# A change to a kernel

A Trainium2 kernel in raw Bass. Each change is traced through the code before it is run; then its result is given, and at the end why.

## The inputs

From the reference program:

~~~python
kernel_name = 'mk_vit_tower_d2_tok_img1024_r4_cc9b58'
~~~

The reference program's inputs, by name, type and shape:

~~~text
x: float32 [128, 3, 64, 64]
L0_tok_W: float32 [256, 768]
L0_tok_b: float32 [256]
L0_tok_pos_emb: float32 [16, 256]
L0_attn_W_attn: float32 [256, 768]
L0_attn_b_attn: float32 [768]
L0_attn_W_proj: float32 [256, 256]
L0_attn_b_proj: float32 [256]
L0_ffn_gate_w: float32 [8, 256]
L0_ffn_gate_b: float32 [8]
L0_ffn_w0: float32 [8, 512, 256]
L0_ffn_b0: float32 [8, 512]
L0_ffn_w1: float32 [8, 512, 256]
L0_ffn_b1: float32 [8, 512]
L0_ffn_w2: float32 [8, 256, 512]
L0_ffn_b2: float32 [8, 256]
L1_attn_W_qkv: float32 [256, 768]
L1_attn_b_qkv: float32 [768]
L1_attn_W_proj: float32 [256, 256]
L1_attn_b_proj: float32 [256]
L1_ffn_Wr: float32 [256, 9]
L1_ffn_Wg: float32 [9, 256, 704]
L1_ffn_Wu: float32 [9, 256, 704]
L1_ffn_Wd: float32 [9, 704, 256]
~~~

## The kernel

This version passes the check below. Parts that the changes do not touch are left out, as marked.

~~~python
from contextlib import ExitStack
import concourse.bass as bass
from concourse import mybir
F32 = mybir.dt.float32
BF16 = mybir.dt.bfloat16
I32 = mybir.dt.int32
U32 = mybir.dt.uint32
ALU = mybir.AluOpType
ACT = mybir.ActivationFunctionType
AX = mybir.AxisListType
P = 128
D = 256
KD = D // P
IMGS, NPATCH = 128, 16
TOK = IMGS * NPATCH
NT = TOK // P
IPT = P // NPATCH
NH, HD = 16, 16
HPC = P // HD
FEAT = 768
KF = FEAT // P
PAD = 48
WIN = HD + PAD
EPS = 1e-5
UNROLL = 4
LAG_RANK = 4
E = (8, 9)
# ... lines 28 to 31 left out
SLOT = 4352
# ... lines 33 to 44 left out
def tower(nc, a, tables, out):
    with ExitStack() as ctx:
        def sb(name, shape, dt=F32):
            return ctx.enter_context(nc.sbuf_tensor(name, shape, dt))
        def sem(name):
            return ctx.enter_context(nc.semaphore(name))
        def sem2(name):
            return [sem(f"{name}_{layer}") for layer in range(2)]
        experts = sb("experts", [P, 9 * SLOT])
        consts = sb("consts", [P, NCONST])
        w_qkv = sb("w_qkv", [P, KD, 3 * D])
        w_proj = sb("w_proj", [P, KD, D])
        bias_qk = sb("bias_qk", [P, 4])
        bias_v = sb("bias_v", [P, D])
        bias_proj = sb("bias_proj", [P, D])
        w_gate = sb("w_gate", [P, KD, 9])
# ... lines 61 to 67 stand in the diff
        k_sb = sb("k_sb", [P, KD, P + PAD])
        v_sb = sb("v_sb", [P, 2, D + PAD])
        spread = sb("spread", [P, 2 * 2 * IPT * P])
        qblk = spread[:, 0:2048].rearrange("p (u g n) -> p u g n", g=HPC, n=16)
        pblk = spread[:, 2048:4096].rearrange("p (g b n) -> p g b n", b=IPT, n=16)
        s_sb = sb("s_sb", [P, 2 * IPT, 16])
        p_sb = sb("p_sb", [P, 2 * IPT, 16])
        s_max = sb("s_max", [P, 2 * IPT])
        s_sum = sb("s_sum", [P, 2 * IPT])
        s_inv = sb("s_inv", [P, 2 * IPT])
# ... lines 78 to 84 stand in the diff
        rstd = sb("rstd", [P, 2])
        upper_bf = sb("upper_bf", [P, P], BF16)
        ones_bf = sb("ones_bf", [P, P], BF16)
        tok_id = sb("tok_id", [P, NT], I32)
# ... lines 89 to 92 left out
        gap = sb("gap", [P, 1])
        egap = sb("egap", [P, 1])
        wgt = sb("wgt", [P, 2])
        pick = sb("pick", [P, 2, 9])
        both_bf = sb("both_bf", [P, 9], BF16)
# ... lines 98 to 123 left out
        def const(name):
            at, n = CONSTS[name]
            return consts[:, at:at + n]
# ... lines 127 to 130 left out
        bias_tok = tail[:, KF * D + 2 * FEAT + D:KF * D + 2 * FEAT + 2 * D]
        by_expert = experts[:, :].rearrange("p (e n) -> p e n", n=SLOT)
        bank = [ctx.enter_context(nc.psum_tensor(f"bank{i}", [P, 512], F32)) for i in range(4)]
        pair45 = ctx.enter_context(nc.psum_tensor("bank45", [P, 2, 512], F32))
        pair67 = ctx.enter_context(nc.psum_tensor("bank67", [P, 2, 512], F32))
        ps_tok, ps_v = bank[0][:, 0:D], bank[0][:, D:2 * D]
# ... lines 137 to 143 stand in the diff
        ps_aT = [bank[0], bank[1]]
        ps_y, ps_gT = bank[2], bank[3]
        consts_in = sem("consts_in")
        small_in = sem2("small_in")
# ... lines 148 to 152 left out
        h_in = [sem(f"h_in_{s}") for s in range(UNROLL)]
        experts_in = sem2("experts_in")
        dummies_in = sem("dummies_in")
        tok_mm = sem("tok_mm")
        h_ready = sem2("h_ready")
# ... lines 158 to 164 stand in the diff
        qblk_ready = sem2("qblk_ready")
        v_mm, v_ready = sem2("v_mm"), sem2("v_ready")
        sc_mm, sm_step, exp_ready, p_ready = sem2("sc_mm"), sem2("sm_step"), sem2("exp_ready"), sem2("p_ready")
        pT_mm, pblk_ready = sem2("pT_mm"), sem2("pblk_ready")
        o_mm, o_ready = sem2("o_mm"), sem2("o_ready")
        oT_mm, oT_ready = sem2("oT_mm"), sem2("oT_ready")
        proj_mm, h2_ready = sem2("proj_mm"), sem2("h2_ready")
# ... lines 172 to 178 stand in the diff
        tt_step, tt_sum = sem2("tt_step"), sem2("tt_sum")
        count_zero, act_pad, w_pad = sem("count_zero"), sem("act_pad"), sem("w_pad")
        waited = sem("waited")
        places_in = [[sem(f"places_in_{layer}_{s}") for s in ("0", "1", "2", "rest")] for layer in range(2)]
        idx_g_ready, gather_in = sem2("idx_g_ready"), sem2("gather_in")
        gT_mm, gT_ready = sem2("gT_mm"), sem2("gT_ready")
# ... lines 185 to 190 left out
        SMALL = 6 * 16
        LN_STEPS = 4
        SM_STEPS = 6
        RT_STEPS = 14
        BLK = HPC
        TT_STEPS = 11
        W_DMAS = (4 * E[0] * 16, 4 * E[1] * 16)
        RESID = [tables["resid"], out]
        NORMED = [tables["normed0"], tables["normed1"]]
# ... lines 200 to 209 left out
        def live(i, lag):
            return not isinstance(i, int) or 0 <= i - lag < NT
        def wait_turn(engine, semaphores, i, d, lag):
            n = len(semaphores)
            at = d - lag
            if live(i, lag):
                if isinstance(i, int):
                    engine.wait_ge(semaphores[at % n], 16 * ((i - lag) // n + 1))
                else:
                    engine.wait_ge(semaphores[at % n], (i - d) * (16 // n) + 16 * (at // n + 1))
        def wait(engine, semaphore, value):
            if not isinstance(value, int) or value > 0:
# ... lines 222 to 227 stand in the diff
            sp.dma_start(consts[:], a["consts"]).then_inc(consts_in, N_CONST)
            sp.dma_start(w_tok, a["w_tok"]).then_inc(tokw_in, 16)
            sp.dma_start(pos, a["pos"]).then_inc(tokw_in, 16)
            sp.dma_start(bias_tok, a["b_tok"].partition_broadcast(P)).then_inc(tokw_in, 16)
            def small(layer):
                sp.dma_start(w_qkv[:], a[f"w_qkv{layer}"]).then_inc(small_in[layer], 16)
# ... lines 234 to 240 left out
            def attention(layer):
                def step(i, d):
                    if layer == 0 and live(i, 0):
                        wait(sp, tok_mm, i - 1)
                        sp.dma_start(patch[:, d % 2], a["patches"][bass.ts(i, P), :].rearrange("p (k n) -> p k n", k=KF)).then_inc(patch_in[d % 2], 16)
                        if isinstance(i, int) and i == 1:
                            small(0)
                            for table, n in ((0, E[0]), (1, E[1])):
                                sp.dma_start(TABLE[table], a[f"empty{table}"]).then_inc(dummies_in, 16)
                            for rows in (RESID[0], NORMED[0], NORMED[1], RESID[1]):
                                sp.dma_start(rows[DUMMY:ROWS, :], a["zeros"]).then_inc(dummies_in, 16)
                    if layer == 1 and live(i, 0):
                        wait_turn(sp, h2_out[1], i, d, 4)
# ... lines 254 to 264 stand in the diff
                sp.wait_ge(entry_out[layer], 32 * NT)
                if layer == 1:
                    sp.wait_ge(idx_s_ready[0], NTILE[0])
                    sp.wait_ge(y_ready[0], NTILE[0])
                def load(j, done):
                    row = sp.value_load(tile_row[0:1, bass.ds(j, 1)], min_val=0, max_val=(E[layer] + 1) * TOK - P)
                    sp.dma_start(places[:, bass.ds(j, 1), :], TABLE[layer][bass.ds(row, P), :].rearrange("p (o n) -> p o n", o=1)).then_inc(done, 16)
                for j in range(3):
                    load(j, places_in[layer][j])
                with sp.Fori(3, NTILE[layer]) as j:
                    load(j, places_in[layer][3])
# ... lines 276 to 282 stand in the diff
            for stored in h2_out[1]:
                sp.wait_ge(stored, 16 * NT // UNROLL)
            sp.wait_ge(dummies_in, 6 * 16)
            sp.wait_ge(added[1], 16 * NTILE[1])
        @block.gpsimd
        def _(pool):
            nc.gpsimd.memset(k_sb[:, :, P:P + PAD], 0.0).then_inc(pad_done, 1)
            nc.gpsimd.memset(v_sb[:, :, D:D + PAD], 0.0).then_inc(pad_done, 1)
            pool.wait_ge(consts_in, N_CONST)
            nc.gpsimd.tensor_copy(upper_bf[:], const("upper")).then_inc(cast_done, 1)
            nc.gpsimd.tensor_copy(ones_bf[:], const("ones")).then_inc(cast_done, 1)
            nc.gpsimd.tensor_copy(tok_id[:], const("tokid")).then_inc(cast_done, 1)
            pool.wait_ge(tokw_in, 48)
# ... lines 296 to 327 stand in the diff
                for stored in xln2_out[layer] + h2_out[layer]:
                    pool.wait_ge(stored, 16 * NT // (2 if stored in xln2_out[layer] else UNROLL))
                def gather(j):
                    if isinstance(j, int):
# ... lines 332 to 341 left out
                def add(j):
# ... lines 343 to 367 left out
        def _(act_e):
            def load_experts(layer):
                for e in range(E[layer]):
                    slot = by_expert[:, e]
                    at = 0
                    for name, n in ((("w_up0", 1024), ("w_gate_h0", 1024), ("w_down0", 1024)) if layer == 0 else
                                    (("w_gate_h1", 1408), ("w_up1", 1408))):
                        act_e.dma_start(slot[:, at:at + n], a[name][e]).then_inc(experts_in[layer], 16)
                        at += n
                    if layer == 0:
                        act_e.dma_start(slot[:, at:at + 1280], a["b_exp"][e:e + 1, :].partition_broadcast(P)).then_inc(experts_in[0], 16)
                    else:
# ... lines 380 to 400 stand in the diff
                        else:
                            wait(act_e, rope_done, 2 * i)
# ... lines 403 to 426 stand in the diff
                hid = HID[layer]
                gv = gated[:, 0:hid] if layer == 0 else gated[:, 0:hid].rearrange("p (s n) -> p s n", s=2)
                def gate(j):
                    wait(act_e, act_ready[layer], j)
                    if layer == 0:
                        act_e.wait_ge(gbias_ready[0], j + 1)
# ... lines 433 to 436 left out
                def turned(j):
# ... lines 438 to 450 left out
            act_e.wait_ge(y_mm[0], NTILE[0])
            act_e.wait_ge(yb_ready[0], NTILE[0])
            load_experts(1)
            attention(1)
# ... lines 455 to 471 stand in the diff
                for c in range(2):
                    dve.wait_ge(sc_mm[layer], 2 * t + c + 1)
                    nc.vector.scalar_tensor_tensor(
                        s_sb[:, c * IPT:(c + 1) * IPT], ps_sc[:, c].rearrange("p (b w) -> p b w", w=WIN)[:, :, 0:16], float(HD) ** -0.5,
                        mask[:, c:c + 1, :].to_broadcast([P, IPT, 16]), ALU.mult, ALU.add).then_inc(step_sem, 1)
                dve.wait_ge(step_sem, s + 2)
# ... lines 478 to 483 stand in the diff
                nc.vector.reciprocal(s_inv[:], s_sum[:]).then_inc(step_sem, 1)
                dve.wait_ge(step_sem, s + 6)
                wait(dve, pT_mm[layer], t)
                nc.vector.tensor_tensor(p_sb[:], s_sb[:], s_inv[:].unsqueeze(2).to_broadcast([P, 16, 16]), ALU.mult).then_inc(p_ready[layer], 1)
            def route(layer, t):
                e = E[layer]
                s = RT_STEPS * t
                st = rt_step[layer]
                dve.wait_ge(route_mm[layer], t + 1)
                if layer == 0:
                    nc.vector.tensor_tensor(logits[:, 0:e], ps_route[:, 0:e], bias_gate[:], ALU.add).then_inc(st, 1)
                else:
                    nc.vector.tensor_copy(logits[:, 0:e], ps_route[:, 0:e]).then_inc(st, 1)
                dve.wait_ge(st, s + 1)
                apart(dve)
                nc.vector.max(top[:], logits[:, 0:e]).then_inc(st, 1)
                dve.wait_ge(st, s + 2)
                apart(dve)
                nc.vector.max_index(top_i[:], top[:], logits[:, 0:e]).then_inc(st, 1)
                nc.vector.tensor_tensor(gap[:], top[:, 1:2], top[:, 0:1], ALU.subtract).then_inc(st, 1)
                dve.wait_ge(st, s + 4)
                nc.vector.tensor_copy(top_f[:], top_i[:, 0:2]).then_inc(st, 1)
                dve.wait_ge(st, s + 5)
                for c in range(2):
# ... lines 508 to 527 stand in the diff
                    nc.vector.tensor_tensor_reduce(prod[:, 0:e], pick[:, c, 0:e], place[:, 0:e], 1.0, 0.0, ALU.mult, ALU.add,
                                                   slot_f[:, c:c + 1]).then_inc(slot_step[layer], 1)
                    dve.wait_ge(slot_step[layer], 3 * t + c + 1)
                nc.vector.tensor_copy(slot_i[:, slot], slot_f[:]).then_inc(slot_step[layer], 1)
                dve.wait_ge(slot_step[layer], 3 * t + 3)
                nc.vector.tensor_copy(entry[:, slot, :, 1].bitcast(F32), wgt[:]).then_inc(wgt_in[layer], 1)
# ... lines 534 to 591 stand in the diff
                dve.wait_ge(slot_step[layer], 3 * NT)
                cnt = count[0:1, 0:e]
                row = lambda name, m: const(name)[0:1, 0:m]
                nc.vector.tensor_tensor(tt_n[:, 0:e], cnt.unsqueeze(2).to_broadcast([1, e, 16]), row("steps", 16).unsqueeze(1).to_broadcast([1, e, 16]), ALU.is_gt).then_inc(st, 1)
# ... lines 596 to 616 left out
            def moe(layer):
# ... lines 618 to 643 left out
                def turned(j):
# ... lines 645 to 659 left out
                with dve.Fori(1, n - 1) as j:
                    hidden(j, expert_of(j))
                    turned(j + 1)
                    weighted(j - 1, expert_of(j - 1))
                hidden(n - 1, expert_of(n - 1))
                weighted(n - 2, expert_of(n - 2))
                weighted(n - 1, expert_of(n - 1))
# ... lines 667 to 676 stand in the diff
                tile_table(layer)
                moe(layer)
        @block.tensor
# ... lines 680 to 685 stand in the diff
                            pe.wait_ge(patch_in[d % 2], 16 * (i // 2 + 1))
                        else:
                            pe.wait_ge(patch_in[d % 2], (i - d) * 8 + 16 * (d // 2 + 1))
                        wait(pe, v_ready[0], i)
# ... lines 690 to 774 stand in the diff
                chunks = HPAD[layer] // P
                parts = 1 if layer == 0 else 2
                width = hid // parts
                at_g, at_u, at_d = (KD * hid, 0, 2 * KD * hid) if layer == 0 else (0, KD * hid, 2 * KD * hid)
                def expert_of(j):
                    return pe.value_load(tile_exp[0:1, bass.ds(j, 1)], min_val=0, max_val=E[layer] - 1)
                def turn_in(j):
                    pe.wait_ge(gather_in[layer], 16 * j + 16)
                    wait(pe, gT_ready[layer], j)
                    for c in range(KD):
                        mm = nc.tensor.transpose(ps_gT[:, c * P:(c + 1) * P], xg[:, c * P:(c + 1) * P], ident)
                    mm.then_inc(gT_mm[layer], 1)
                def into(ps, at, e, done):
                    for s in range(parts):
                        for k in range(KD):
                            mm = nc.tensor.matmul(ps[:, s, 0:width], xgT[:, k],
# ... lines 791 to 800 left out
                def turn_act(j):
                    pe.wait_ge(act_ready[layer], j + 1)
                    wait(pe, aT_ready[layer], parts * j)
                    for c in range(chunks):
                        mm = nc.tensor.transpose(ps_aT[c // 4][:, (c % 4) * P:(c % 4 + 1) * P], act[:, c * P:(c + 1) * P], ident)
                    mm.then_inc(aT_mm[layer], 1)
                def down(j, e):
                    pe.wait_ge(aT_ready[layer], parts * (j + 1))
                    wait(pe, yb_ready[0] if layer == 0 else y_ready[1], j)
                    for k in range(chunks):
                        mm = nc.tensor.matmul(ps_y[:, 0:D], actT[:, k], experts[:, bass.ds(e * SLOT + at_d + k * D, D)],
# ... lines 812 to 819 left out
                first = expert_of(0)
# ... lines 821 to 837 left out
            pe.wait_ge(consts_in, N_CONST)
# ... lines 839 to 848 stand in the diff
    p = np.arange(P)
# ... lines 850 to 877 left out
def kernel(**inputs):
# ... lines 879 to 906 left out
    for layer, w, b in ((0, "L0_attn_W_attn", "L0_attn_b_attn"), (1, "L1_attn_W_qkv", "L1_attn_b_qkv")):
# ... lines 908 to 912 left out
    for layer in range(2):
# ... lines 914 to 922 left out
    tables = {
        "resid": nc.dram_tensor("resid", (ROWS, D), F32, kind="Internal").ap(),
        "normed0": nc.dram_tensor("normed0", (ROWS, D), F32, kind="Internal").ap(),
        "normed1": nc.dram_tensor("normed1", (ROWS, D), F32, kind="Internal").ap(),
# ... lines 927 to 933 left out
~~~

## The check

Each version is built for the chip and then run in the instruction-level simulator with its race detector on. The run must end, and the outputs must be finite and agree with the reference within bounds. A version can fail by a data race, a semaphore race, a deadlock, NaN or inf, wrong values, a read of memory that it has not written, or a refusal by the build. The simulator fills memory that was never written with NaN and refuses most reads of bytes that still belong to an earlier tile.

## Change 1, to the kernel above

~~~diff
--- before.py
+++ after.py
@@ -61,7 +61,8 @@
         bias_gate = sb("bias_gate", [P, 8])
         h = sb("h", [P, UNROLL, D])
         xln = sb("xln", [P, D])
-        xlnT = sb("xlnT", [P, KD, P])
+        turned = sb("turned", [P, 2, KD, P])
+        xlnT, xln2T = turned[:, 0], turned[:, 1]
         qk_raw = sb("qk_raw", [P, 4, P])
         rot = sb("rot", [P, 4, P])
         q_sb = sb("q_sb", [P, KD, P])
@@ -78,7 +79,6 @@
         o_sb = sb("o_sb", [P, D])
         oT = sb("oT", [P, KD, P])
         xln2 = sb("xln2", [P, 2, D])
-        xln2T = sb("xln2T", [P, KD, P])
         stats = sb("stats", [P, 2, 6])
         moments = sb("moments", [P, 2, 2])
         var_eps = sb("var_eps", [P, 2])
@@ -137,7 +137,7 @@
         ps_xT, ps_x2T = bank[1][:, 0:D], bank[1][:, D:2 * D]
         ps_qk, ps_swap = bank[2], bank[3]
         ps_sc = pair45[:, :, :]
-        ps_pT, ps_proj = pair45[:, 0, 0:D], pair45[:, 1, 0:D]
+        ps_pT, ps_proj = bank[3][:, D:2 * D], pair45[:, 1, 0:D]
         ps_o = pair67[:, :, :]
         ps_oT, ps_route, ps_rank = pair67[:, 0, 0:D], pair67[:, 1, 0:9], bank[3][:, 0:32]
         ps_g, ps_u = pair45, pair67
@@ -158,7 +158,7 @@
         hb_ready = sem2("hb_ready")
         ln_step = sem2("ln_step")
         rstd_ready, rstd2_ready = sem2("rstd_ready"), sem2("rstd2_ready")
-        xT_mm, xT_ready = sem2("xT_mm"), sem2("xT_ready")
+        turned_mm, turned_ready = sem2("turned_mm"), sem2("turned_ready")
         qk_mm, qk_ready = sem2("qk_mm"), sem2("qk_ready")
         swap_mm, cos_ready, rot_ready = sem("swap_mm"), sem("cos_ready"), sem("rot_ready")
         rope_done = sem("rope_done")
@@ -172,7 +172,6 @@
         ln2_step = sem2("ln2_step")
         h2_out = [[sem(f"h2_out_{layer}_{s}") for s in range(UNROLL)] for layer in range(2)]
         xln2_out = [[sem(f"xln2_out_{layer}_{s}") for s in range(2)] for layer in range(2)]
-        x2T_mm, x2T_ready = sem2("x2T_mm"), sem2("x2T_ready")
         route_mm, rt_step, egap_ready = sem2("route_mm"), sem2("rt_step"), sem2("egap_ready")
         rank_mm, entry_ready, entry_out = sem2("rank_mm"), sem2("entry_ready"), sem2("entry_out")
         slot_step, wgt_in = sem2("slot_step"), sem2("wgt_in")
@@ -222,6 +221,10 @@
                 engine.wait_ge(semaphore, value)
         def apart(engine):
             engine.sem_inc(waited, 1)
+        def in_heads(x, part):
+            return x[:, 2 * part:2 * part + 2].rearrange("p c (b n) -> p (c b) n", n=NPATCH)
+        def rotary(name):
+            return const(name).unsqueeze(1).to_broadcast([P, KD * IPT, NPATCH])
         block = ctx.enter_context(nc.Block())
         @block.sync
         def _(sp):
@@ -254,11 +257,11 @@
                         apart(sp)
                         wait(sp, ln2_step[1], LN_STEPS * (i - 3))
                         sp.dma_start(h[:, d], RESID[0][bass.ts(i, P), :]).then_inc(h_in[d], 16)
-                    if live(i, 2):
-                        wait(sp, h2_ready[layer], i - 1)
-                        sp.dma_start(RESID[layer][bass.ts(i - 2, P), :], h[:, (d - 2) % UNROLL]).then_inc(h2_out[layer][(d - 2) % UNROLL], 16)
-                        wait(sp, ln2_step[layer], LN_STEPS * (i - 1))
-                        sp.dma_start(NORMED[layer][bass.ts(i - 2, P), :], xln2[:, d % 2]).then_inc(xln2_out[layer][d % 2], 16)
+                    if live(i, 3):
+                        wait(sp, h2_ready[layer], i - 2)
+                        sp.dma_start(RESID[layer][bass.ts(i - 3, P), :], h[:, (d - 3) % UNROLL]).then_inc(h2_out[layer][(d - 3) % UNROLL], 16)
+                        wait(sp, ln2_step[layer], LN_STEPS * (i - 2))
+                        sp.dma_start(NORMED[layer][bass.ts(i - 3, P), :], xln2[:, (d - 3) % 2]).then_inc(xln2_out[layer][(d - 3) % 2], 16)
                 steps(sp, step)
             def moe(layer):
                 sp.wait_ge(tt_step[layer], TT_STEPS)
@@ -276,7 +279,7 @@
             attention(0)
             moe(0)
             sp.wait_ge(added[0], 16 * NTILE[0])
-            sp.wait_ge(oT_mm[0], NT)
+            sp.wait_ge(proj_mm[0], NT)
             small(1)
             attention(1)
             moe(1)
@@ -296,32 +299,28 @@
             nc.gpsimd.tensor_tensor(pos, pos, bias_tok, ALU.add).then_inc(pos_done, 1)
             def attention(layer):
                 def step(i, d):
+                    if live(i, 3):
+                        wait(pool, ln2_step[layer], LN_STEPS * (i - 3) + 3)
+                        nc.gpsimd.tensor_tensor(rstd[:, 1:2], var_eps[:, 1:2], const("nhalf"), ALU.pow).then_inc(rstd2_ready[layer], 1)
                     if live(i, 0):
                         wait(pool, ln_step[layer], LN_STEPS * i + 3)
                         nc.gpsimd.tensor_tensor(rstd[:, 0:1], var_eps[:, 0:1], const("nhalf"), ALU.pow).then_inc(rstd_ready[layer], 1)
-                        if layer == 0:
-                            if isinstance(i, int) and i == 0:
-                                pool.wait_ge(small_in[0], SMALL + 16)
-                        elif isinstance(i, int) and i == 0:
-                            pool.wait_ge(small_in[1], SMALL)
+                        if isinstance(i, int) and i == 0:
+                            pool.wait_ge(small_in[layer], SMALL + 16 * (1 - layer))
                         wait(pool, ln_step[layer], LN_STEPS * (i + 1))
                         nc.gpsimd.tensor_tensor(h[:, d], h[:, d], bias_proj[:], ALU.add).then_inc(hb_ready[layer], 1)
-                        if layer == 1:
-                            wait(pool, qk_ready[1], 4 * (i + 1))
-                            wait(pool, swap_mm, i + 1)
-                            raw = qk_raw[:].rearrange("p c (b n) -> p (c b) n", n=NPATCH)
-                            nc.gpsimd.tensor_tensor(raw, raw, const("cos").unsqueeze(1).to_broadcast([P, 4 * IPT, NPATCH]), ALU.mult).then_inc(cos_ready, 1)
-                    if live(i, 2):
-                        wait(pool, ln2_step[layer], LN_STEPS * (i - 2) + 3)
-                        nc.gpsimd.tensor_tensor(rstd[:, 1:2], var_eps[:, 1:2], const("nhalf"), ALU.pow).then_inc(rstd2_ready[layer], 1)
                     if live(i, 4):
+                        wait(pool, entry_out[layer], 32 * (i - 4))
                         wait(pool, entry_ready[layer], i - 3)
                         for c in range(2):
                             apart(pool)
                             nc.gpsimd.indirect_dma_start(
                                 out=TABLE[layer], out_offset=bass.IndirectOffsetOnAxis(slot_i[:, d, c:c + 1], 0),
                                 in_=entry[:, d, c], in_offset=None).then_inc(entry_out[layer], 16)
-                        pool.wait_ge(entry_out[layer], 32 * (i - 3))
+                    if layer == 1 and live(i, 0):
+                        for part in range(2):
+                            wait(pool, qk_ready[1], 4 * i + 2 * part + 2)
+                            nc.gpsimd.tensor_tensor(in_heads(rot, part), in_heads(qk_raw, part), rotary("cos"), ALU.mult).then_inc(cos_ready, 1)
                 steps(pool, step)
             def moe(layer):
                 n = NTILE[layer]
@@ -380,21 +379,26 @@
                         act_e.dma_start(slot[:, at:at + 1280].rearrange("p (k n) -> p k n", n=D), a["w_down1"][e, 0:640, :].rearrange("(k p) n -> p k n", p=P)).then_inc(experts_in[1], 16)
                         act_e.dma_start(slot[0:64, at + 1280:at + 1536], a["w_down1"][e, 640:704, :]).then_inc(experts_in[1], 16)
             def attention(layer):
+                def take_heads(t, s):
+                    wait(act_e, o_mm[layer], 2 * t + s + 1)
+                    nc.scalar.activation(o_sb[:, s * P:(s + 1) * P].rearrange("p (g n) -> p g n", n=HD),
+                                         ps_o[:, s].rearrange("p (g w) -> p g w", w=WIN)[:, :, 0:HD], ACT.Copy).then_inc(o_ready[layer], 1)
                 def step(i, d):
-                    if live(i, 0):
-                        wait(act_e, xT_mm[layer], i + 1)
-                        wait(act_e, v_mm[layer], i)
-                        nc.scalar.activation(xlnT[:].rearrange("p c n -> p (c n)"), ps_xT, ACT.Copy).then_inc(xT_ready[layer], 1)
+                    if live(i, 0) or live(i, 3):
+                        wait(act_e, turned_mm[layer], i + 1)
+                        if live(i, 0):
+                            wait(act_e, v_mm[layer], i)
+                        if live(i, 3):
+                            wait(act_e, route_mm[layer], i - 3)
+                        lo, hi = 0 if live(i, 0) else 1, 2 if live(i, 3) else 1
+                        nc.scalar.activation(turned[:, lo:hi].rearrange("p s c n -> p (s c n)"), bank[1][:, lo * D:hi * D], ACT.Copy).then_inc(turned_ready[layer], 1)
                     if live(i, 1):
                         wait(act_e, sm_step[layer], SM_STEPS * (i - 1) + 4)
                         nc.scalar.activation(s_sb[:], s_sb[:], ACT.Exp).then_inc(exp_ready[layer], 1)
                     if live(i, 2):
-                        wait(act_e, o_mm[layer], i - 1)
                         wait(act_e, oT_mm[layer], i - 2)
-                        nc.scalar.activation(o_sb[:].rearrange("p (s g n) -> p s g n", s=2, n=HD),
-                                             ps_o.rearrange("p s (g w) -> p s g w", w=WIN)[:, :, :, 0:HD], ACT.Copy).then_inc(o_ready[layer], 1)
+                        take_heads(i - 2, 0)
                     if live(i, 0):
-                        wait(act_e, qk_mm[layer], i + 1)
                         if layer == 0:
                             wait(act_e, qblk_ready[0], BLK * i)
                             wait(act_e, sc_mm[0], 2 * i)
@@ -403,24 +407,24 @@
                         if isinstance(i, int) and i == 0:
                             act_e.wait_ge(small_in[layer], SMALL + 16 * (1 - layer))
                             act_e.wait_ge(pad_done, 2)
+                        wait(act_e, qk_mm[layer], i + 1)
                         for c in range(4):
                             to = qk_raw[:, c] if layer else (q_sb[:, c] if c < 2 else k_sb[:, c - 2, 0:P])
                             nc.scalar.activation(to, ps_qk[:, c * P:(c + 1) * P], ACT.Identity, bias=bias_qk[:, c:c + 1]).then_inc(qk_ready[layer], 1)
+                    if live(i, 3):
+                        wait(act_e, rt_step[layer], RT_STEPS * (i - 3) + 4)
+                        wait(act_e, rt_step[layer], RT_STEPS * (i - 4) + 13)
+                        nc.scalar.activation(egap[:], gap[:], ACT.Exp).then_inc(egap_ready[layer], 1)
                     if live(i, 2):
+                        take_heads(i - 2, 1)
                         wait(act_e, oT_mm[layer], i - 1)
                         wait(act_e, proj_mm[layer], i - 2)
                         nc.scalar.activation(oT[:].rearrange("p c n -> p (c n)"), ps_oT, ACT.Copy).then_inc(oT_ready[layer], 1)
                     if live(i, 1):
                         wait(act_e, pT_mm[layer], i)
-                        wait(act_e, o_mm[layer], i - 1)
+                        wait(act_e, o_mm[layer], 2 * (i - 1))
                         for b in range(IPT):
                             nc.scalar.activation(pblk[:, :, b], ps_pT.rearrange("p (g n) -> p g n", n=16), ACT.Copy, scale=const("block")[:, b:b + 1]).then_inc(pblk_ready[layer], 1)
-                    if live(i, 3):
-                        wait(act_e, x2T_mm[layer], i - 2)
-                        wait(act_e, route_mm[layer], i - 3)
-                        nc.scalar.activation(xln2T[:].rearrange("p c n -> p (c n)"), ps_x2T, ACT.Copy).then_inc(x2T_ready[layer], 1)
-                        wait(act_e, rt_step[layer], RT_STEPS * (i - 3) + 4)
-                        nc.scalar.activation(egap[:], gap[:], ACT.Exp).then_inc(egap_ready[layer], 1)
                 steps(act_e, step)
             def moe(layer):
                 n = NTILE[layer]
@@ -455,17 +459,20 @@
             moe(1)
         @block.vector
         def _(dve):
-            def layer_norm(x, to, slot, semaphore, inverse, i):
-                s = LN_STEPS * i
-                nc.vector.bn_stats(stats[:, slot], x).then_inc(semaphore, 1)
-                dve.wait_ge(semaphore, s + 1)
-                apart(dve)
-                nc.vector.bn_aggr(moments[:, slot], stats[:, slot]).then_inc(semaphore, 1)
-                dve.wait_ge(semaphore, s + 2)
-                nc.vector.tensor_scalar(var_eps[:, slot:slot + 1], moments[:, slot, 1:2], EPS, None, ALU.add).then_inc(semaphore, 1)
-                dve.wait_ge(inverse, i + 1)
-                nc.vector.tensor_scalar(to, x, moments[:, slot, 0:1], rstd[:, slot:slot + 1], ALU.subtract, ALU.mult).then_inc(semaphore, 1)
-            def softmax(layer, t):
+            def layer_norms(*norms):
+                for x, to, slot, done, inverse, i in norms:
+                    nc.vector.bn_stats(stats[:, slot], x).then_inc(done, 1)
+                for x, to, slot, done, inverse, i in norms:
+                    dve.wait_ge(done, LN_STEPS * i + 1)
+                    apart(dve)
+                    nc.vector.bn_aggr(moments[:, slot], stats[:, slot]).then_inc(done, 1)
+                for x, to, slot, done, inverse, i in norms:
+                    dve.wait_ge(done, LN_STEPS * i + 2)
+                    nc.vector.tensor_scalar(var_eps[:, slot:slot + 1], moments[:, slot, 1:2], EPS, None, ALU.add).then_inc(done, 1)
+                for x, to, slot, done, inverse, i in norms:
+                    dve.wait_ge(inverse, i + 1)
+                    nc.vector.tensor_scalar(to, x, moments[:, slot, 0:1], rstd[:, slot:slot + 1], ALU.subtract, ALU.mult).then_inc(done, 1)
+            def softmax(layer, t, meanwhile):
                 s = SM_STEPS * t
                 step_sem = sm_step[layer]
                 mask = const(f"mask{layer}").rearrange("p (c k) -> p c k", c=2)
@@ -478,6 +485,7 @@
                 nc.vector.tensor_reduce(s_max[:], s_sb[:], AX.X, ALU.max).then_inc(step_sem, 1)
                 dve.wait_ge(step_sem, s + 3)
                 nc.vector.tensor_tensor(s_sb[:], s_sb[:], s_max[:].unsqueeze(2).to_broadcast([P, 16, 16]), ALU.subtract).then_inc(step_sem, 1)
+                meanwhile()
                 dve.wait_ge(exp_ready[layer], t + 1)
                 nc.vector.tensor_reduce(s_sum[:], s_sb[:], AX.X, ALU.add).then_inc(step_sem, 1)
                 dve.wait_ge(step_sem, s + 5)
@@ -508,20 +516,20 @@
                     nc.vector.tensor_scalar(pick[:, c, 0:e], const("eidx")[:, 0:e], top_f[:, c:c + 1], None, ALU.is_equal).then_inc(st, 1)
                 dve.wait_ge(st, s + 7)
                 nc.vector.tensor_tensor(both_bf[:, 0:e], pick[:, 0, 0:e], pick[:, 1, 0:e], ALU.add).then_inc(st, 1)
-                dve.wait_ge(egap_ready[layer], t + 1)
-                nc.vector.tensor_scalar(wgt[:, 1:2], egap[:], 1.0, None, ALU.add).then_inc(st, 1)
-                dve.wait_ge(st, s + 9)
-                nc.vector.reciprocal(wgt[:, 0:1], wgt[:, 1:2]).then_inc(st, 1)
-                dve.wait_ge(st, s + 10)
-                nc.vector.tensor_tensor(wgt[:, 1:2], wgt[:, 0:1], egap[:], ALU.mult).then_inc(st, 1)
             def entries(layer, t, slot):
                 e = E[layer]
                 s = RT_STEPS * t
                 st = rt_step[layer]
+                dve.wait_ge(egap_ready[layer], t + 1)
+                nc.vector.tensor_scalar(wgt[:, 1:2], egap[:], 1.0, None, ALU.add).then_inc(st, 1)
                 dve.wait_ge(rank_mm[layer], t + 1)
                 nc.vector.tensor_tensor(place[:, 0:e], ps_rank[:, 0:e], count[:, 0:e], ALU.add).then_inc(st, 1)
-                dve.wait_ge(st, s + 12)
+                dve.wait_ge(st, s + 9)
+                nc.vector.reciprocal(wgt[:, 0:1], wgt[:, 1:2]).then_inc(st, 1)
+                dve.wait_ge(st, s + 10)
                 nc.vector.tensor_tensor(count[:, 0:e], count[:, 0:e], ps_rank[:, 16:16 + e], ALU.add).then_inc(st, 1)
+                dve.wait_ge(st, s + 11)
+                nc.vector.tensor_tensor(wgt[:, 1:2], wgt[:, 0:1], egap[:], ALU.mult).then_inc(st, 1)
                 nc.vector.tensor_tensor(place[:, 0:e], place[:, 0:e], const("eoff")[:, 0:e], ALU.add).then_inc(st, 1)
                 dve.wait_ge(st, s + 14)
                 for c in range(2):
@@ -534,58 +542,65 @@
                 dve.wait_ge(wgt_in[layer], t + 1)
                 nc.vector.tensor_copy(entry[:, slot, :, 0], tok_id[:, bass.ds(t, 1)].to_broadcast([P, 2])).then_inc(entry_ready[layer], 1)
             def attention(layer):
+                def spread_queries(i):
+                    wait(dve, sc_mm[layer], 2 * i)
+                    for g in range(HPC):
+                        nc.vector.tensor_scalar(qblk[:, :, g], q_sb[:].rearrange("p c (b n) -> p (c b) n", n=16), const("block")[:, g:g + 1], None, ALU.mult).then_inc(qblk_ready[layer], 1)
                 def step(i, d):
+                    second, first = [], []
+                    if live(i, 3):
+                        wait(dve, proj_mm[layer], i - 2)
+                        wait(dve, hb_ready[layer], i - 2)
+                        hh = h[:, (d - 3) % UNROLL]
+                        nc.vector.tensor_tensor(hh, ps_proj, hh, ALU.add).then_inc(h2_ready[layer], 1)
+                        wait(dve, h2_ready[layer], i - 2)
+                        wait_turn(dve, xln2_out[layer], i, d, 5)
+                        wait(dve, turned_mm[layer], i - 1)
+                        second = [(hh, xln2[:, (d - 3) % 2], 1, ln2_step[layer], rstd2_ready[layer], i - 3)]
                     if live(i, 0):
+                        first = [(h[:, d], xln[:], 0, ln_step[layer], rstd_ready[layer], i)]
                         if layer == 0:
+                            if second:
+                                layer_norms(*second)
+                                second = []
                             wait(dve, tok_mm, i + 1)
                             wait_turn(dve, h2_out[0], i, d, 4)
                             wait(dve, ln2_step[0], LN_STEPS * (i - 3))
                             nc.vector.tensor_tensor(h[:, d], ps_tok, pos, ALU.add).then_inc(h_ready[0], 1)
                             dve.wait_ge(h_ready[0], i + 1)
+                        elif isinstance(i, int):
+                            dve.wait_ge(h_in[d], 16 * (i // UNROLL + 1))
                         else:
-                            if isinstance(i, int):
-                                dve.wait_ge(h_in[d], 16 * (i // UNROLL + 1))
-                            else:
-                                dve.wait_ge(h_in[d], (i - d) * (16 // UNROLL) + 16)
-                        wait(dve, xT_mm[layer], i)
-                        layer_norm(h[:, d], xln[:], 0, ln_step[layer], rstd_ready[layer], i)
-                    if live(i, 4):
+                            dve.wait_ge(h_in[d], (i - d) * (16 // UNROLL) + 16)
+                        wait(dve, turned_mm[layer], i)
+                    layer_norms(*second, *first)
+                    if live(i, 1):
+                        softmax(layer, i - 1, lambda: entries(layer, i - 4, d) if live(i, 4) else None)
+                    elif live(i, 4):
                         entries(layer, i - 4, d)
-                    if live(i, 1):
-                        softmax(layer, i - 1)
+                    if live(i, 3):
+                        route(layer, i - 3)
                     if live(i, 0) and layer == 0:
                         wait(dve, qk_ready[0], 4 * i + 2)
-                        wait(dve, sc_mm[layer], 2 * i)
-                        for g in range(HPC):
-                            nc.vector.tensor_scalar(qblk[:, :, g], q_sb[:].rearrange("p c (b n) -> p (c b) n", n=16), const("block")[:, g:g + 1], None, ALU.mult).then_inc(qblk_ready[0], 1)
+                        spread_queries(i)
+                    if live(i, 0) and layer == 1:
+                        for part in range(2):
+                            wait(dve, cos_ready, 2 * i + part + 1)
+                            wait(dve, swap_mm, 2 * i + part + 1)
+                            nc.vector.tensor_tensor(in_heads(qk_raw, part), ps_swap[:, part * D:(part + 1) * D].rearrange("p (b n) -> p b n", n=NPATCH),
+                                                    rotary("sin"), ALU.mult).then_inc(rot_ready, 1)
+                            wait(dve, rot_ready, 2 * i + part + 1)
+                            wait(dve, sc_mm[1], 2 * i)
+                            to = q_sb[:] if part == 0 else k_sb[:, :, 0:P]
+                            nc.vector.tensor_tensor(to, rot[:, 2 * part:2 * part + 2], qk_raw[:, 2 * part:2 * part + 2], ALU.add).then_inc(rope_done, 1)
+                        wait(dve, rope_done, 2 * i + 1)
+                        spread_queries(i)
                     if live(i, 0):
+                        if isinstance(i, int) and i == 0:
+                            dve.wait_ge(small_in[layer], SMALL + 16 * (1 - layer))
                         wait(dve, v_mm[layer], i + 1)
+                        wait(dve, o_mm[layer], 2 * (i - 1))
                         nc.vector.tensor_tensor(v_sb[:, d % 2, 0:D], ps_v, bias_v[:], ALU.add).then_inc(v_ready[layer], 1)
-                    if live(i, 0) and layer == 1:
-                        wait(dve, swap_mm, i + 1)
-                        rotv = rot[:].rearrange("p c (b n) -> p (c b) n", n=NPATCH)
-                        nc.vector.tensor_tensor(rotv, ps_swap[:].rearrange("p (b n) -> p b n", n=NPATCH),
-                                                const("sin").unsqueeze(1).to_broadcast([P, 4 * IPT, NPATCH]), ALU.mult).then_inc(rot_ready, 1)
-                        wait(dve, rot_ready, i + 1)
-                        wait(dve, cos_ready, i + 1)
-                        wait(dve, sc_mm[1], 2 * i)
-                        nc.vector.tensor_tensor(q_sb[:], rot[:, 0:2], qk_raw[:, 0:2], ALU.add).then_inc(rope_done, 1)
-                        nc.vector.tensor_tensor(k_sb[:, :, 0:P], rot[:, 2:4], qk_raw[:, 2:4], ALU.add).then_inc(rope_done, 1)
-                        wait(dve, rope_done, 2 * i + 2)
-                        wait(dve, sc_mm[layer], 2 * i)
-                        for g in range(HPC):
-                            nc.vector.tensor_scalar(qblk[:, :, g], q_sb[:].rearrange("p c (b n) -> p (c b) n", n=16), const("block")[:, g:g + 1], None, ALU.mult).then_inc(qblk_ready[1], 1)
-                    if live(i, 2):
-                        wait(dve, proj_mm[layer], i - 1)
-                        wait(dve, hb_ready[layer], i - 1)
-                        hh = h[:, (d - 2) % UNROLL]
-                        nc.vector.tensor_tensor(hh, ps_proj, hh, ALU.add).then_inc(h2_ready[layer], 1)
-                        wait(dve, h2_ready[layer], i - 1)
-                        wait_turn(dve, xln2_out[layer], i, d, 4)
-                        wait(dve, x2T_mm[layer], i - 3)
-                        layer_norm(hh, xln2[:, d % 2], 1, ln2_step[layer], rstd2_ready[layer], i - 2)
-                    if live(i, 3):
-                        route(layer, i - 3)
                 steps(dve, step)
             def tile_table(layer):
                 e, n, st = E[layer], NTILE[layer], tt_step[layer]
@@ -667,10 +682,7 @@
             dve.wait_ge(consts_in, N_CONST)
             dve.wait_ge(cast_done, 3)
             dve.wait_ge(pos_done, 1)
-            dve.wait_ge(small_in[0], SMALL + 16)
             for layer in range(2):
-                if layer == 1:
-                    dve.wait_ge(small_in[1], SMALL)
                 nc.vector.memset(count[:], 0.0).then_inc(count_zero, 1)
                 dve.wait_ge(count_zero, layer + 1)
                 attention(layer)
@@ -680,6 +692,12 @@
         def _(pe):
             ident = const("ident")
             def attention(layer):
+                def attend(lo, hi, d):
+                    for g in range(lo, hi):
+                        mm = nc.tensor.matmul(ps_o[:, g // 8, (g % 8) * WIN:(g % 8 + 1) * WIN],
+                                              pblk[:, g].rearrange("p b n -> p (b n)"),
+                                              v_sb[:, d % 2, g * HD:g * HD + WIN], start=True, stop=True)
+                    return mm
                 def step(i, d):
                     if layer == 0 and live(i, 0):
                         if isinstance(i, int):
@@ -690,85 +708,98 @@
                         for k in range(KF):
                             mm = nc.tensor.matmul(ps_tok, patch[:, d % 2, k], w_tok[:, k], start=k == 0, stop=k == KF - 1)
                         mm.then_inc(tok_mm, 1)
-                    if live(i, 4):
-                        e = E[layer]
-                        wait(pe, rt_step[layer], RT_STEPS * (i - 4) + 8)
-                        if layer == 1:
-                            wait(pe, rot_ready, min(i, NT) if isinstance(i, int) else i)
-                        nc.tensor.matmul(ps_rank[:, 0:e], upper_bf[:], both_bf[:, 0:e], start=True, stop=True)
-                        mm = nc.tensor.matmul(ps_rank[:, 16:16 + e], ones_bf[:], both_bf[:, 0:e], start=True, stop=True)
-                        mm.then_inc(rank_mm[layer], 1)
                     if live(i, 1):
                         wait(pe, qblk_ready[layer], BLK * i)
                         wait(pe, qk_ready[layer], 4 * i)
                         if layer == 1:
                             wait(pe, rope_done, 2 * i)
-                        wait(pe, pblk_ready[layer], BLK * (i - 1))
-                        wait(pe, h2_ready[layer], i - 2)
                         for c in range(KD):
+                            if c == 1:
+                                wait(pe, h2_ready[layer], i - 2)
                             for b in range(IPT):
                                 mm = nc.tensor.matmul(ps_sc[:, c, b * WIN:(b + 1) * WIN], qblk[:, c * IPT + b].rearrange("p g n -> p (g n)"),
                                                       k_sb[:, c, b * 16:b * 16 + WIN], start=True, stop=True)
                             mm.then_inc(sc_mm[layer], 1)
-                    if live(i, 0):
-                        wait(pe, ln_step[layer], LN_STEPS * (i + 1))
-                        wait(pe, x2T_ready[layer], i - 3)
-                        for c in range(KD):
-                            mm = nc.tensor.transpose(ps_xT[:, c * P:(c + 1) * P], xln[:, c * P:(c + 1) * P], ident)
-                        mm.then_inc(xT_mm[layer], 1)
+                    if live(i, 4):
+                        e = E[layer]
+                        wait(pe, rt_step[layer], RT_STEPS * (i - 4) + 8)
+                        wait(pe, pblk_ready[layer], BLK * min(i - 1, NT) if isinstance(i, int) else BLK * (i - 1))
+                        if layer == 1:
+                            wait(pe, rot_ready, 2 * min(i, NT) if isinstance(i, int) else 2 * i)
+                        nc.tensor.matmul(ps_rank[:, 0:e], upper_bf[:], both_bf[:, 0:e], start=True, stop=True)
+                        mm = nc.tensor.matmul(ps_rank[:, 16:16 + e], ones_bf[:], both_bf[:, 0:e], start=True, stop=True)
+                        mm.then_inc(rank_mm[layer], 1)
+                    if live(i, 0) or live(i, 3):
+                        wait(pe, turned_ready[layer], i)
+                        if live(i, 0):
+                            wait(pe, ln_step[layer], LN_STEPS * (i + 1))
+                            for c in range(KD):
+                                mm = nc.tensor.transpose(ps_xT[:, c * P:(c + 1) * P], xln[:, c * P:(c + 1) * P], ident)
+                        if live(i, 3):
+                            wait(pe, ln2_step[layer], LN_STEPS * (i - 2))
+                            for c in range(KD):
+                                mm = nc.tensor.transpose(ps_x2T[:, c * P:(c + 1) * P], xln2[:, (d - 3) % 2, c * P:(c + 1) * P], ident)
+                        mm.then_inc(turned_mm[layer], 1)
                     if live(i, 2):
                         wait(pe, pblk_ready[layer], BLK * (i - 1))
                         wait(pe, v_ready[layer], i - 1)
                         wait(pe, oT_ready[layer], i - 2)
-                        wait(pe, rt_step[layer], RT_STEPS * (i - 4) + 1)
-                        for g in range(NH):
-                            mm = nc.tensor.matmul(ps_o[:, g // 8, (g % 8) * WIN:(g % 8 + 1) * WIN],
-                                                  pblk[:, g].rearrange("p b n -> p (b n)"),
-                                                  v_sb[:, d % 2, g * HD:g * HD + WIN], start=True, stop=True)
-                        mm.then_inc(o_mm[layer], 1)
+                        attend(0, 8, d).then_inc(o_mm[layer], 1)
+                    if live(i, 3):
+                        wait(pe, turned_ready[layer], i + 1)
+                        wait(pe, o_ready[layer], 2 * (i - 2))
+                        e = E[layer]
+                        for k in range(KD):
+                            mm = nc.tensor.matmul(ps_route[:, 0:e], xln2T[:, k], w_gate[:, k, 0:e], start=k == 0, stop=k == KD - 1)
+                        mm.then_inc(route_mm[layer], 1)
                     if live(i, 0):
-                        wait(pe, xT_ready[layer], i + 1)
+                        if isinstance(i, int) and i == 0:
+                            pe.wait_ge(small_in[layer], SMALL + 16 * (1 - layer))
+                        wait(pe, turned_ready[layer], i + 1)
                         wait(pe, qk_ready[layer], 4 * i)
                         for c in range(4):
                             for k in range(KD):
                                 mm = nc.tensor.matmul(ps_qk[:, c * P:(c + 1) * P], w_qkv[:, k, c * P:(c + 1) * P], xlnT[:, k],
                                                       start=k == 0, stop=k == KD - 1)
                         mm.then_inc(qk_mm[layer], 1)
-                        for k in range(KD):
-                            mm = nc.tensor.matmul(ps_v, xlnT[:, k], w_qkv[:, k, 2 * D:3 * D], start=k == 0, stop=k == KD - 1)
-                        mm.then_inc(v_mm[layer], 1)
                     if live(i, 2):
-                        wait(pe, o_ready[layer], i - 1)
-                        for c in range(KD):
-                            mm = nc.tensor.transpose(ps_oT[:, c * P:(c + 1) * P], o_sb[:, c * P:(c + 1) * P], ident)
-                        mm.then_inc(oT_mm[layer], 1)
+                        wait(pe, rt_step[layer], RT_STEPS * (i - 3) + 1)
+                        attend(8, 12, d)
                     if layer == 1 and live(i, 0):
-                        wait(pe, qk_ready[1], 4 * (i + 1))
-                        wait(pe, rot_ready, i)
-                        wait(pe, rt_step[1], RT_STEPS * (i - 4) + 13)
-                        mm = nc.tensor.matmul(ps_swap[:], const("swap"), qk_raw[:].rearrange("p c n -> p (c n)"), start=True, stop=True)
-                        mm.then_inc(swap_mm, 1)
+                        wait(pe, rot_ready, 2 * i)
+                        wait(pe, rt_step[1], RT_STEPS * (i - 4) + 12)
+                        wait(pe, pblk_ready[1], BLK * (i - 1))
+                        for c in range(4):
+                            wait(pe, qk_ready[1], 4 * i + c + 1)
+                            mm = nc.tensor.matmul(ps_swap[:, c * P:(c + 1) * P], const("swap"), qk_raw[:, c], start=True, stop=True)
+                            if c % 2:
+                                mm.then_inc(swap_mm, 1)
+                    if live(i, 2):
+                        attend(12, 16, d).then_inc(o_mm[layer], 1)
                     if live(i, 1):
                         wait(pe, p_ready[layer], i)
+                        wait(pe, rt_step[layer], RT_STEPS * (i - 4) + 12)
+                        if layer == 1:
+                            wait(pe, rot_ready, 2 * min(i + 1, NT) if isinstance(i, int) else 2 * (i + 1))
                         for c in range(2):
                             mm = nc.tensor.transpose(ps_pT[:, c * P:(c + 1) * P],
                                                      p_sb[:, c * IPT:(c + 1) * IPT].rearrange("p b k -> p (b k)"), ident)
                         mm.then_inc(pT_mm[layer], 1)
                     if live(i, 2):
+                        wait(pe, o_ready[layer], 2 * (i - 1))
+                        for c in range(KD):
+                            mm = nc.tensor.transpose(ps_oT[:, c * P:(c + 1) * P], o_sb[:, c * P:(c + 1) * P], ident)
+                        mm.then_inc(oT_mm[layer], 1)
+                    if live(i, 0):
+                        wait(pe, v_ready[layer], i)
+                        for k in range(KD):
+                            mm = nc.tensor.matmul(ps_v, xlnT[:, k], w_qkv[:, k, 2 * D:3 * D], start=k == 0, stop=k == KD - 1)
+                        mm.then_inc(v_mm[layer], 1)
+                    if live(i, 2):
                         wait(pe, oT_ready[layer], i - 1)
                         for k in range(KD):
                             mm = nc.tensor.matmul(ps_proj, oT[:, k], w_proj[:, k], start=k == 0, stop=k == KD - 1)
                         mm.then_inc(proj_mm[layer], 1)
-                    if live(i, 3):
-                        wait(pe, ln2_step[layer], LN_STEPS * (i - 2))
-                        for c in range(KD):
-                            mm = nc.tensor.transpose(ps_x2T[:, c * P:(c + 1) * P], xln2[:, (d - 3) % 2, c * P:(c + 1) * P], ident)
-                        mm.then_inc(x2T_mm[layer], 1)
-                        wait(pe, x2T_ready[layer], i - 2)
-                        e = E[layer]
-                        for k in range(KD):
-                            mm = nc.tensor.matmul(ps_route[:, 0:e], xln2T[:, k], w_gate[:, k, 0:e], start=k == 0, stop=k == KD - 1)
-                        mm.then_inc(route_mm[layer], 1)
                 steps(pe, step)
             def moe(layer):
                 n, hid = NTILE[layer], HID[layer]
@@ -839,10 +870,7 @@
             pe.wait_ge(tokw_in, 48)
             pe.wait_ge(cast_done, 3)
             pe.wait_ge(pad_done, 2)
-            pe.wait_ge(small_in[0], SMALL + 16)
             for layer in range(2):
-                if layer == 1:
-                    pe.wait_ge(small_in[1], SMALL)
                 attention(layer)
                 moe(layer)
 def _constants(np):
~~~

### Trace

1. Hunks in diff order.
 - `turned` [P,2,KD,P] replaces `xlnT` and `xln2T`.
 - `ps_pT` moves from bank 4 to bank 3, columns 256:512.
 - `turned_mm` and `turned_ready` replace the xT and x2T semaphores.
 - `in_heads` and `rotary` are added.
 - SP: stores move from lag 2 to lag 3, and `small(1)` waits on `proj_mm[0]`.
 - Pool: rstd2 moves first at lag 3, the `entry_out` wait moves, and cos writes `rot` in two parts.
 - ACT: `take_heads` is split per bank, there is one joint `turned` evacuation, and egap moves.
 - DVE: `layer_norms` is merged, `entries` runs inside softmax, the weight steps are renumbered, and rope is split by part.
 - PE: blocks are reordered, attention is in three pieces, and swap is four matmuls with two increments.
 - The start waits on `small_in` move into step 0.

2. Do the renumbered RT steps still total 14? `route` gives logits 1, max 2, index 3, gap 4, top_f 5, picks 6 and 7, both 8. `entries` gives egap+1 at 9, place at 10, reciprocal at 11, count at 12, product at 13, place+eoff at 14. Step 12 overwrites `count` after `s + 10`, so place has read it. Product waits for `s + 11`. The total is 14. ACT's rewrite of egap waits for `RT_STEPS * (i - 4) + 13`, the last reader.

3. Are the joint transposes guarded? PE increments `turned_mm` once per step from i=0 to NT+2=18, and ACT matches it. PE waits for `turned_ready, i` before writing bank 1. DVE rewrites `xln` after `turned_mm, i`. At i=5 it rewrites the slot of `xln2` tile 0, transposed at step 3, after `turned_mm` 4. ACT rewrites `turned[:,0]` after `v_mm, i` and `turned[:,1]` after `route_mm, i - 3`. At i=0 only half 0 is written and read, so no unwritten data is taken. The `def turned(j)` helpers are local to `moe`.

4. Lag-3 stores: SP at step i stores tile i-3, `h` after `h2_ready` i-2 and `xln2` after `ln2_step` 4(i-2). In layer 0 DVE reuses `h[:, d]` at step i after the store of tile i-4, which SP issues in step i-1. `xln2` waits at lag 5 for the same slot. No cycle appears here.

5. Attention output: `attend(0, 8)` writes bank 6 after `oT_ready, i - 2`. Routing writes bank 7 after `o_ready` 2(i-2), so tile i-3's second half has been read. `attend(8, 12)` waits for `RT_STEPS * (i - 3) + 1`, when logits have left bank 7. `take_heads(…, 0)` reads bank 6 while PE fills bank 7, which are separate banks. The oT transpose waits for both heads to be taken.

6. Entry buffers: DVE writes slot d for tile i-4, last used by tile i-8. At i=8 that is tile 0. Before `entries`, DVE has `rstd_ready` 9, which Pool issues in step 8 after step 7, where it waited for `entry_out` 32·3. Tiles 0 to 2 have landed, so slot 0 is free. In the tail, rstd2 gives the same ordering through i=18, enough for `entries` at i=19.

7. Bank 3 holds rank, pT and swap. Rank waits for `pblk_ready` 8·(i-1), and in layer 1 for `rot_ready` 2i. pT waits for RT step 12 and, in layer 1, `rot_ready` 2(i+1). Swap waits for `rot_ready, 2 * i`, RT step 12 and `pblk_ready`. Accesses by different instruction groups are therefore kept apart by bank.

8. What happens inside the swap group? PE runs
 `mm = nc.tensor.matmul(ps_swap[:, c * P:(c + 1) * P], const("swap"), qk_raw[:, c], ...)`
 for c=0..3, with `if c % 2: mm.then_inc(swap_mm, 1)`. `ps_swap` is `bank[3]`, one 2 KiB bank of 512 fp32 columns. After c=1, `swap_mm` is 2i+1. DVE part 0 waits for `cos_ready` 2i+1 and `swap_mm` 2i+1, then reads `ps_swap[:, 0:256]`. PE goes on to c=2 and c=3, held only by `qk_ready` 4i+3 and 4i+4, which come from ACT.

9. Does another wait put the part 0 read behind c=3? Cos part 0 in Pool needs only `qk_ready` 4i+2. DVE's earlier softmax and `route` waits concern PE work issued before the swap. At layer 1, i=0, no softmax or route exists: DVE finishes the norm and waits at `cos_ready` 1 and `swap_mm` 1, while c=2 and c=3 may still be pending. `rot_ready` 2i was met before c=0, so it cannot hold c=2. Nothing orders the VectorE read with the TensorE writes in bank 3, all 128 partitions. The columns differ (0:256 against 256:512). The Trainium skill's PSUM page says disjoint columns do not help: a TensorE write and a VectorE read in one bank and quadrant at once raise `PSUM_COLLISION`, and it advises guarding by bank. The old single matmul with one increment had no such overlap.

10. Are the SBUF bytes of the same change sound? DVE overwrites `qk_raw[:, 0:2]` after swap c=0,1 and cos part 0 have read them; c=2,3 read other columns. Pool rewrites `rot` for tile i after `qk_ready` 4i+2, whose ACT instructions followed `rope_done, 2 * i`. These hold.

11. Could something hang first? In layer 1, step i, PE's pT waits for `rot_ready` 2i+2. DVE reaches that once softmax, `route` and both swap parts are done. Softmax needs `exp_ready` and only the previous step's pT. Pool's cos waits behind `entry_ready` i-3, supplied by `meanwhile()` earlier in DVE's step. ACT's second `take_heads` needs `attend(12, 16)`, which follows the swap, while its four qk writes precede it. `v_mm` follows on PE before DVE asks for it. No circle closes.

12. Start: PE, ACT, Pool and DVE each wait for `small_in` before weights or biases at i=0. SP issues `small(0)` in step 1 without needing anything from those weights. `small(1)` follows `proj_mm[0]` at NT, and `added[0]` covers routing.

13. The only fault found is the unordered same-bank pair in step 8, present from the first layer-1 tile. Layer 0 has no swap and should run through. The remaining doubt is whether the detector demands ordering for disjoint columns of a bank or only sees a collision in time; the dispatch makes the overlap likely. The forecast is a PSUM bank conflict between swap matmul c=2 or c=3 and the part 0 sin multiply.

Verdict before the run: it fails with a data race (chance of passing: 17 in 100).

### Result

The version failed with a data race.

~~~text
PsumBankConflict: PSUM bank conflict (core 0): DVE READ(bank3) and the earlier PE WRITE(bank3) both use PSUM bank 3, partitions 0-31, and nothing orders them: the earlier instruction is PE instruction #1552 and engine DVE is only synchronized with PE instructions through #1550.
Prior Instruction I-5480 :  PE Matmult wait:S[qk_ready_1]>=4 out=[dt.float32@bank3_set+384:[[512, 128], [1, 128]]] in=[dt.float32@qk_raw_set+384:[[512, 128], [1, 128]], dt.float32@consts_set+128:[[788, 128], [1, 128]]] start_tensor_calc=True stop_tensor_calc=True tile_size=(128, 128) tile_position=(0, 0)  update:S[swap_mm]++1
Current Instruction I-3208 : DVE TensorTensor wait:S[swap_mm]>=1 out=[dt.float32@qk_raw_set:[[512, 128], [1, 256]]] in=[dt.float32@bank3_set:[[512, 128], [1, 256]], dt.float32@consts_set+528:[[788, 128], [0, 16], [1, 16]]] op=AluOpType.mult  update:S[rot_ready]++1
~~~

## Trying a fix

Steps 8 and 9 of the trace found this. PE instruction #1552 is swap matmul c=3 of tile 0, writing `bank3` from column 384; I-3208 is the part 0 sin multiply with `S[swap_mm]>=1`, covering PE only through #1550, matmul c=1. The read needs the increment after c=3.

~~~diff
--- before.py
+++ after.py
@@ -587,5 +587,5 @@
                         for part in range(2):
                             wait(dve, cos_ready, 2 * i + part + 1)
-                            wait(dve, swap_mm, 2 * i + part + 1)
+                            wait(dve, swap_mm, 2 * i + 2)
                             nc.vector.tensor_tensor(in_heads(qk_raw, part), ps_swap[:, part * D:(part + 1) * D].rearrange("p (b n) -> p b n", n=NPATCH),
                                                     rotary("sin"), ALU.mult).then_inc(rot_ready, 1)
~~~

Both parts now read bank 3 only after all four swap matmuls, and the next writers of the bank already wait for `rot_ready`. Matmuls c=2 and c=3 need only the four ACT writes of `qk_raw`, which do not wait for this tile's rope, so no cycle arises. The split cos, sin and add steps stay. Layer 1 beyond tile 0 was not reached, so a hidden fault in the reordered waits is the main risk. Chance of passing: 85 in 100.

The patched version passed the check.

The run confirms that waiting for `swap_mm` 2i+2 removes the conflict and that no second fault appears in the simulator; the patched version was not run on a chip. The patch cures the fault and keeps the split rope. It gives up the overlap of the part 0 sin multiply with c=2 and c=3. The increment after c=1 now releases nobody, so `if c % 2:` could give way to one increment after the loop, if the wait for `swap_mm` is lowered to `i + 1` with it.

## Why change 1 failed

The rule is that an increment vouches only for matmuls up to the one that carries it, and every write by another engine to the bank and quadrants that a reader uses must be ordered before the read or after it. Here nothing held c=2 and c=3 until the part 0 read was done, and the patch puts the read after them. The Trainium skill's TensorE page says matmuls complete in program order, so the increment after c=3 covers all four. Before the change one matmul carried one increment. On a chip the PSUM page supports harm if the accesses overlap; how often they do was not run.

The trace in hindsight. Steps 8 and 9 decided it, and both hold: the increment after c=1, the part 0 read, and the pending c=2 and c=3 at layer 1, i=0.

Step 7's "Accesses by different instruction groups are therefore kept apart by bank" covers rank, pT and swap as groups; step 8 supplies the swap's own gap. Step 11 leaves out that softmax also waits for `sc_mm` 2t+c+1; those matmuls stand earlier in PE's step, so its conclusion stands, and the patched version ran to the end.

The result settles step 13's doubt: the checker demands ordering even for disjoint columns of one bank. The trace named no second fault, and the passing run showed none.

To carry over. When one PSUM producer is split into several matmuls with an early semaphore increment, check whether the reader it releases shares a bank and a 32-partition quadrant with the matmuls still to come. If it does, let the reader wait for them, hold them until the read is done, or give them another bank. Disjoint columns do not separate a TensorE write from a VectorE read.
